# A change to a kernel

A Trainium2 kernel in raw Bass. Each change is traced through the code before it is run; then its result is given, and at the end why.

## The inputs

From the reference program:

~~~python
kernel_name = 'mk_decoder_preln_d4_seqx_r8_1f1ff6'
~~~

The reference program's inputs, by name, type and shape:

~~~text
x: float32 [8, 256, 128]
ctx_1024: float32 [8, 512, 128]
mask_BxSxS2_ik1: int32 [8, 256, 512]
mask_SxS2_ik0: int32 [256, 512]
L0_attn_wq: float32 [128, 1024]
L0_attn_wk_down: float32 [128, 64]
L0_attn_wv_down: float32 [128, 64]
L0_attn_wk_up: float32 [32, 128]
L0_attn_wv_up: float32 [32, 128]
L0_attn_wo: float32 [1024, 128]
L0_xattn_w_q: float32 [128, 128]
L0_xattn_w_k: float32 [128, 128]
L0_xattn_w_v: float32 [128, 128]
L0_xattn_w_o: float32 [128, 128]
L0_ffn_gate_w: float32 [16, 128]
L0_ffn_w1: float32 [16, 128, 512]
L0_ffn_w2: float32 [16, 512, 128]
L1_attn_Wq: float32 [8, 128, 16]
L1_attn_bq: float32 [8, 16]
L1_attn_Wk: float32 [8, 128, 16]
L1_attn_bk: float32 [8, 16]
L1_attn_Wv: float32 [8, 128, 16]
L1_attn_bv: float32 [8, 16]
L1_attn_Wc2q: float32 [8, 16, 8]
L1_attn_bc2q: float32 [8, 8]
L1_attn_Wo: float32 [128, 128]
L1_attn_bo: float32 [128]
L1_attn_g1: float32 [128]
L1_attn_beta1: float32 [128]
L1_attn_g2: float32 [128]
L1_attn_beta2: float32 [128]
L1_attn_W1: float32 [128, 512]
L1_attn_b1: float32 [512]
L1_attn_Wm: float32 [512, 8]
L1_attn_bm: float32 [8]
L1_attn_Wqo: float32 [8, 512]
L1_attn_bqo: float32 [512]
L1_attn_W2: float32 [512, 128]
L1_attn_b2: float32 [128]
L1_xattn_Wq: float32 [128, 128]
L1_xattn_bq: float32 [128]
L1_xattn_Wk: float32 [128, 128]
L1_xattn_bk: float32 [128]
L1_xattn_Wv: float32 [128, 128]
L1_xattn_bv: float32 [128]
L1_xattn_Wo: float32 [128, 128]
L1_xattn_bo: float32 [128]
L1_ffn_gate_query: float32 [16, 128]
L1_ffn_log_temp: float32 []
L1_ffn_w1: float32 [16, 128, 512]
L1_ffn_b1: float32 [16, 512]
L1_ffn_w2: float32 [16, 512, 128]
L1_ffn_b2: float32 [16, 128]
L2_attn_Wq: float32 [128, 1024]
L2_attn_Wkv: float32 [128, 512]
L2_attn_Wo: float32 [1024, 128]
L2_attn_bo: float32 [128]
L2_xattn_Wq: float32 [128, 128]
L2_xattn_bq: float32 [128]
L2_xattn_Wk: float32 [128, 128]
L2_xattn_bk: float32 [128]
L2_xattn_Wv: float32 [128, 128]
L2_xattn_bv: float32 [128]
L2_ffn_gate_w: float32 [8, 128]
L2_ffn_expert_gate: float32 [8, 352, 128]
L2_ffn_expert_up: float32 [8, 352, 128]
L2_ffn_expert_down: float32 [8, 128, 352]
L2_ffn_shared_gate: float32 [352, 128]
L2_ffn_shared_up: float32 [352, 128]
L2_ffn_shared_down: float32 [128, 352]
L3_attn_Wa: float32 [3072, 128]
L3_attn_Wout_w: float32 [128, 1024]
L3_attn_Wout_b: float32 [128]
L3_xattn_Wq: float32 [128, 128]
L3_xattn_bq: float32 [128]
L3_xattn_Wk: float32 [128, 128]
L3_xattn_bk: float32 [128]
L3_xattn_Wv: float32 [128, 128]
L3_xattn_bv: float32 [128]
L3_xattn_Wo: float32 [128, 128]
L3_xattn_bo: float32 [128]
L3_ffn_router_w: float32 [32, 128]
L3_ffn_router_b: float32 [32]
L3_ffn_weights1: float32 [32, 128, 32]
L3_ffn_bias1: float32 [32, 32]
L3_ffn_weights2: float32 [32, 32, 128]
L3_ffn_bias2: float32 [32, 128]
~~~

## The kernel

This version passes the check below. Parts that the changes do not touch are left out, as marked.

~~~python
import concourse.bass as bass
from concourse import mybir
from concourse.alu_op_type import AluOpType as ALU
from contextlib import ExitStack
import struct
import numpy as np
F32 = mybir.dt.float32
BF16 = mybir.dt.bfloat16
I32 = mybir.dt.int32
U32 = mybir.dt.uint32
ACT = mybir.ActivationFunctionType
AX = mybir.AxisListType.X
P = 128
B = 8
S = 256
QT = S // P
# ... lines 17 to 19 left out
QUARTER = 4
# ... lines 21 to 30 left out
        self.sem, self.per_pass = sem, per_pass
# ... lines 32 to 36 left out
    def __init__(self, sem, per_batch, skipped=0):
        self.sem, self.per_batch, self.skipped = sem, per_batch, skipped
def wait_tally(eng, tally, b, k):
    count = (b - tally.skipped) * tally.per_batch + k
    if count > 0:
        eng.wait_ge(tally.sem, count)
Q_SLOTS = (0, 1, 2, 0, 1)
K_SLOTS = (2, 0, 1, 2)
STACK_ROWS = (((0, 1, 1), (24, 2, 1), (48, 0, 1)), ((56, 2, 0), (80, 0, 0), (104, 1, 0)))
MAX_ROWS = (P - 3, 0)
def store_parts(eng, name, dram, parts, stored):
    if name == "q":
        eng.dma_start(dram[0:3].rearrange("i p k -> p i k"), parts[:]).then_inc(stored, 16)
        eng.dma_start(dram[3:5].rearrange("i p k -> p i k"), parts[:, 0:2, :]).then_inc(stored, 16)
    else:
# ... lines 52 to 63 stand in the diff
    def __init__(self, nc, ctx, prefix):
        self.nc, self.ctx, self.prefix, self.used, self.steps = nc, ctx, prefix, [], []
    def __call__(self, name):
        self.used.append(self.ctx.enter_context(self.nc.semaphore(self.prefix + name)))
# ... lines 68 to 74 left out
    def clear(self):
# ... lines 76 to 82 left out
        with self.nc.Block() as block:
            @block.sync
            def _(sp):
                for first, end in runs:
                    sp.sem_clear(range(first, end))
# ... lines 88 to 90 left out
        self.sem = ctx.enter_context(nc.semaphore(name + "_weights_ahead"))
# ... lines 92 to 120 left out
def plan_rows(a, cfg):
    nkc, heads, kd = cfg["kchunks"], cfg["chunks"] * P // cfg["kd"], cfg["kd"]
    if cfg.get("latent"):
        a.take("q_turned", [heads, P])
        a.take("k_up", [kd])
        a.take("v_up", [kd])
        a.take("o_heads", [heads, P])
# ... lines 128 to 155 left out
def attention_cross(nc, x_sb, const, w, cfg, ahead, prologue):
    H, HD, KT = 16, 8, KX // P
# ... lines 158 to 161 left out
    HALF = H // 2
# ... lines 163 to 165 left out
    def put(kind, k, time, phase, batches=range(B)):
# ... lines 167 to 179 left out
    for quarter, time in enumerate((-7, -6, -5, -3)):
        put("stack", quarter, time, END, later)
    put("v", 0, 3, END)
    for half in range(2):
        put("negate", half, HALF * (half + 1) - 1, END)
        put("m", half, HALF * (half + 1) + 1, END)
# ... lines 186 to 196 left out
    order = [o for slot, phase, o in sorted(steps, key=lambda s: s[0:2])]
# ... lines 198 to 202 left out
    EARLY = ("ln_done", "ln_pool", "x_full", "x_out", "q_full", "q_out", "k_full", "k_out", "q_split", "k_split", "q_stored", "k_stored")
    with ExitStack() as ctx:
        sb = lambda n, s, d=F32: ctx.enter_context(nc.sbuf_tensor(cfg["name"] + n, s, d))
        ps = lambda n, s, d=F32: ctx.enter_context(nc.psum_tensor(cfg["name"] + n, s, d))
        sem = Semaphores(nc, ctx, cfg["name"])
# ... lines 208 to 212 left out
        if masked:
            mask_q, mask_k = prologue.masks["q"], prologue.masks["k"]
# ... lines 215 to 222 left out
        rest = {"q": sb("q_rest", [P, S]), "k": sb("k_rest", [P, KX])}
        parts = {"q": sb("q_parts", [P, 3, S], BF16), "k": sb("k_parts", [P, 3, KX], BF16)}
        q_dram = nc.dram_tensor(cfg["name"] + "q_dram", [5, P, S], BF16)
        k_dram = nc.dram_tensor(cfg["name"] + "k_dram", [4, P, KX], BF16)
        stacks = prologue.stacks
        q_stack, k_stack = stacks["q"], stacks["k"]
        v = sb("v", [P, 2, KT, H, 32])
        mx = sb("mx", [P, QT, H])
        mrest = sb("mrest", [P, QT, H])
        mparts = sb("mparts", [P, QT, 8, H], BF16)
        m_rows = sb("m_rows", [P, 2, S], BF16)
        p_ring = sb("p_ring", [P, RING, 2 * BANK])
        oT = sb("oT", [P, GROUPS, S])
        inverse = sb("inverse", [P, QT, H])
        heads_out = sb("heads_out", [P, QT, H, HD])
        headsT = sb("headsT", [P, S])
        ps_s = ps("ps_s", [P, S_SLOTS, 2, BANK])
        ps_t = ps("ps_t", [P, T_BANKS, BANK])
        ps_o = ps("ps_o", [P, 2, S])
        tally = lambda n, per_batch: Tally(sem(n), per_batch, 1 if n in EARLY or n.startswith("stacked") else 0)
        cleared = sem("cleared")
        src_loaded = tally("src_loaded", 16)
        ln_done, ln_pool, biased = tally("ln_done", 3 * QT + 1), tally("ln_pool", 1), tally("biased", 1)
        full = {n: tally(n + "_full", c) for n, c in (("x", 1), ("q", 1), ("k", 1), ("v", 1), ("s", H), ("m", 2), ("t", 2 * H),
                                                     ("norm", 1), ("turned", 1), ("y", 1))}
        out = {n: tally(n + "_out", c) for n, c in (("x", 1), ("q", 1), ("k", 1), ("v", 1), ("s", H), ("m", 2), ("t", 2 * H),
# ... lines 249 to 256 stand in the diff
        def place_in(kind, k):
            return 2 * k[0] + k[1] if kind == "t" else (k if kind in ("s", "m") else 0)
        def wait_full(eng, o):
            wait_tally(eng, full[o[0]], o[2], place_in(o[0], o[1]) + 1)
        def wait_out(eng, o):
            wait_tally(eng, out[o[0]], o[2], place_in(o[0], o[1]) + 1)
        def t_bank(o):
# ... lines 264 to 269 stand in the diff
            x, r, part = whole[name], rest[name], parts[name]
            zero = const["zero"][:].broadcast_to(list(x.shape))
            eng.tensor_tensor(part[:, 0, :], x[:], zero, ALU.add).then_inc(steps.sem, 1)
            wait_tally(eng, steps, b, 1)
            eng.tensor_tensor(r[:], x[:], part[:, 0, :], ALU.subtract).then_inc(steps.sem, 1)
# ... lines 275 to 277 left out
            eng.tensor_tensor(part[:, 2, :], r[:], part[:, 1, :], ALU.subtract).then_inc(steps.sem, 1)
        def load_stack(eng, name, quarter, b):
            stack, dram, stored = (q_stack, q_dram, q_stored) if name == "q" else (k_stack, k_dram, k_stored)
            wait_tally(eng, stored, b, 32)
            load_quarter(eng, name, stack, dram, b % 2, quarter, stacked[quarter].sem)
        with nc.Block() as block:
            @block.sync
            def _(sp):
                if ahead.own:
                    ahead.load(sp)
                for kind, k, b in order:
                    par = b % 2
                    if kind == "ln" and b >= 2:
                        wait_out(sp, ("v", 0, b - 2))
                        sp.dma_start(sources[:, par, :], w["ctxT"][b]).then_inc(src_loaded.sem, 16)
                    if kind == "split_k":
                        wait_tally(sp, k_split, b, 4)
                        store_parts(sp, "k", k_dram, parts["k"], k_stored.sem)
# ... lines 296 to 307 stand in the diff
                        load_stack(sp, "k", k, b)
                        load_stack(sp, "q", k, b)
            @block.gpsimd
            def _(pool):
                for kind, k, b in order:
# ... lines 313 to 322 left out
                    if kind == "split_k":
                        for quarter in stacked:
                            wait_tally(pool, quarter, b, 0)
                        wait_out(pool, ("k", 0, b))
                        split(pool, "k", k_split, b)
                    if kind == "split_q":
                        for quarter in stacked:
                            wait_tally(pool, quarter, b, 0)
                        wait_out(pool, ("q", 0, b))
                        split(pool, "q", q_split, b)
                    if kind == "begin":
                        pool.memset(v[:, 0], 1.0).then_inc(cleared, 1)
                    if kind == "clear":
                        pool.memset(v[:, 1], 1.0).then_inc(cleared, 1)
                        pool.memset(mparts[:], 0.0).then_inc(cleared, 1)
            @block.vector
            def _(dve):
                for o in order:
                    kind, k, b = o
                    par = b % 2
                    if kind == "ln":
                        for t in range(QT):
# ... lines 345 to 351 left out
                    if kind == "ln_rest":
                        wait_tally(dve, ln_pool, b, 1)
                        wait_tally(dve, full["x"], b, 0)
                        for t in range(QT):
                            dve.tensor_scalar(xn[:, t, :], x_sb[:, b * QT + t, :], mean_var[:, t, 0:1], rstd[:, t:t + 1],
                                              ALU.subtract, ALU.mult).then_inc(ln_done.sem, 1)
                    if kind == "begin":
                        ahead.loaded(dve)
                    if kind == "s":
# ... lines 361 to 374 stand in the diff
                        wait_tally(dve, out["s"], b, HALF * (k + 1))
                        if k == 0:
                            wait_tally(dve, full["m"], b, 0)
                            if b == 0:
                                dve.wait_ge(cleared, 3)
                        else:
                            wait_tally(dve, full["m"], b, 1)
                        dve.tensor_scalar(mparts[:, :, 0, hs], mx[:, :, hs], -1.0, None, ALU.mult).then_inc(m_steps.sem, 1)
                        wait_tally(dve, m_steps, b, 4 * k + 1)
                        dve.scalar_tensor_tensor(mparts[:, :, 1, hs], mx[:, :, hs], -1.0, mparts[:, :, 0, hs], ALU.mult,
                                                 ALU.subtract).then_inc(m_steps.sem, 1)
                        dve.scalar_tensor_tensor(mrest[:, :, hs], mx[:, :, hs], -1.0, mparts[:, :, 0, hs], ALU.mult,
                                                 ALU.subtract).then_inc(m_steps.sem, 1)
                        wait_tally(dve, m_steps, b, 4 * k + 3)
                        dve.tensor_tensor(mparts[:, :, 2, hs], mrest[:, :, hs], mparts[:, :, 1, hs], ALU.subtract).then_inc(m_steps.sem, 1)
                    if kind == "v" and qk_bias:
                        wait_full(dve, o)
                        if b < 2:
                            dve.wait_ge(cleared, b + 1)
                        if b >= 2:
                            wait_tally(dve, pv_done, b - 1, 0)
                        for t in range(KT):
                            last = dve.tensor_tensor(v[:, par, t, :, 0:HD],
                                                     s_bank(o)[:, 0, t * P:(t + 1) * P].rearrange("p (h d) -> p h d", h=H),
                                                     b_v[:].rearrange("p (h d) -> p h d", h=H), ALU.add)
                        last.then_inc(out["v"].sem, 1)
                    if kind == "norm":
                        wait_full(dve, o)
                        blocks = s_bank(o).rearrange("p t (h c) -> p t h c", c=32)
# ... lines 404 to 411 left out
                    if kind == "y":
# ... lines 413 to 416 left out
                        dve.tensor_tensor(rows, rows, s_bank(o)[:, 0, 0:S].rearrange("p (t k) -> p t k", t=QT), ALU.add).then_inc(out["y"].sem, 1)
            @block.scalar
            def _(act):
                for o in order:
                    kind, k, b = o
                    par = b % 2
                    if kind == "x":
                        wait_full(act, o)
                        act.activation(xT[:], t_bank(o)[:, 0:S], ACT.Copy).then_inc(out["x"].sem, 1)
                    if kind == "q":
                        wait_full(act, o)
                        wait_tally(act, q_split, b, 0)
                        if qk_bias:
                            act.activation(whole["q"][:], t_bank(o)[:, 0:S], ACT.Identity, bias=b_q[:]).then_inc(out["q"].sem, 1)
                        else:
                            act.activation(whole["q"][:], t_bank(o)[:, 0:S], ACT.Copy).then_inc(out["q"].sem, 1)
                    if kind == "k":
# ... lines 434 to 437 left out
                        if qk_bias:
                            act.activation(whole["k"][:], t_bank(o), ACT.Identity, bias=b_k[:]).then_inc(out["k"].sem, 1)
                        else:
                            act.activation(whole["k"][:], t_bank(o), ACT.Copy).then_inc(out["k"].sem, 1)
                    if kind == "v" and not qk_bias:
                        wait_full(act, o)
                        if b < 2:
                            act.wait_ge(cleared, b + 1)
                        if b >= 2:
                            wait_tally(act, pv_done, b - 1, 0)
                        act.activation(v[:, par, :, :, 0:HD], s_bank(o)[:, 0, :].rearrange("p (t h d) -> p t h d", t=KT, h=H),
                                       ACT.Copy).then_inc(out["v"].sem, 1)
                    if kind == "t":
                        u, j = k
                        wait_full(act, o)
                        read = H * b + u - RING
                        if read >= 0 and j == 0 and u % GH == 0:
                            wait_tally(act, pv_done, 0, read // GH + 1)
                        act.activation(p_ring[:, u % RING, j * BANK:(j + 1) * BANK], t_bank(o), ACT.Exp, scale=scale).then_inc(out["t"].sem, 1)
                    if kind == "m":
# ... lines 458 to 463 stand in the diff
                            wait_tally(act, full["norm"], b, 0)
                        act.activation(oT[:, k, :], outputs(k), ACT.Copy).then_inc(o_done.sem, 1)
                    if kind == "turned":
                        wait_full(act, o)
                        wait_tally(act, full["y"], b, 0)
                        act.activation(headsT[:], t_bank(o)[:, 0:S], ACT.Copy).then_inc(out["turned"].sem, 1)
            @block.tensor
            def _(pe):
                for o in order:
# ... lines 473 to 478 left out
                    if kind == "x":
                        wait_tally(pe, ln_done, b + 1, 0)
                        for t in range(QT):
                            last = pe.transpose(t_bank(o)[:, t * P:(t + 1) * P], xn[:, t, :], const["ident"][:])
                        last.then_inc(full["x"].sem, 1)
                    if kind == "q":
                        wait_out(pe, ("x", 0, b))
                        pe.matmul(t_bank(o)[:, 0:S], w_q, xT[:], start=True, stop=True).then_inc(full["q"].sem, 1)
                    if kind == "k":
# ... lines 488 to 490 left out
                            wait_tally(pe, src_loaded, b - 2, 16)
                        pe.matmul(t_bank(o), w_k, sources[:, par, :], start=True, stop=True).then_inc(full["k"].sem, 1)
                    if kind == "v":
                        for t in range(KT):
# ... lines 495 to 507 stand in the diff
                    if kind == "m":
                        wait_tally(pe, m_steps, b, 4 * (k + 1))
                        for t in range(QT):
                            last = pe.transpose(t_bank(o).bitcast(BF16)[:, t * P:(t + 1) * P],
                                                mparts[:, t, :, :].rearrange("p a h -> p (a h)"), const["ident_bf"][:])
                        last.then_inc(full["m"].sem, 1)
# ... lines 514 to 520 stand in the diff
                            if masked:
                                last = pe.matmul(dst, const["ident_bf"][:], mask_k[:, kt, :], start=False, stop=True)
                        last.then_inc(full["t"].sem, 1)
                    if kind == "values":
                        wait_tally(pe, out["t"], b, 2 * GH * (k + 1))
# ... lines 526 to 534 left out
                    if kind == "norm":
                        wait_tally(pe, o_done, b, GROUPS)
                        for t in range(QT):
                            for g in range(GROUPS):
                                last = pe.transpose(s_bank(o)[:, t, g * P:(g + 1) * P], oT[:, g, t * P:(t + 1) * P], const["ident"][:])
                        last.then_inc(full["norm"].sem, 1)
                    if kind == "turned":
                        wait_out(pe, ("norm", 0, b))
                        for t in range(QT):
                            last = pe.transpose(t_bank(o)[:, t * P:(t + 1) * P], heads_out[:, t].rearrange("p h d -> p (h d)"),
                                                const["ident"][:])
                        last.then_inc(full["turned"].sem, 1)
                    if kind == "y":
                        wait_out(pe, ("turned", 0, b))
                        for t in range(QT):
                            last = pe.matmul(s_bank(o)[:, 0, t * P:(t + 1) * P], headsT[:, t * P:(t + 1) * P], w_o[:, 0, :], start=True, stop=True)
                        last.then_inc(full["y"].sem, 1)
        sem.clear()
class Prologue:
    def __init__(self, nc, ctx, name, ahead, stacks, bias, masks):
        self.name, self.ahead, self.stacks, self.bias = name, ahead, stacks, bias
        self.stacked = [ctx.enter_context(nc.semaphore(f"{name}first_stacked_{j}_")) for j in range(4)]
        self.q_dram = nc.dram_tensor(name + "first_q_dram", [5, P, S], BF16)
        self.k_dram = nc.dram_tensor(name + "first_k_dram", [4, P, KX], BF16)
        self.masks = masks
    def load_stack(self, eng, name, quarter):
        load_quarter(eng, name, self.stacks[name], self.q_dram if name == "q" else self.k_dram, 0, quarter, self.stacked[quarter])
def attention_rows(nc, x_sb, const, w, cfg, ahead, follow, stacks, opening, prologue):
# ... lines 563 to 581 left out
    def put(kind, b, k=0):
        if 0 <= b < B:
            order.append((kind, b, k))
    for u in range(-2 * U, B * U + 2 * U + 1):
        b, part = divmod(u, U)
        first, second = cfg["slots"][part]
# ... lines 588 to 592 left out
        for kind, k, off in first:
# ... lines 594 to 597 left out
        if prologue is not None and 0 <= u - 6 * U < len(FIRST):
            for kind in FIRST[u - 6 * U]:
                order.append((kind, 0, 0))
        if prologue is not None and prologue.masks is not None and u in (3 * U + 1, 4 * U + 1):
# ... lines 602 to 606 left out
        for kind, k, off in second:
# ... lines 608 to 624 left out
    with ExitStack() as ctx:
        sb = lambda n, s, d=F32: ctx.enter_context(nc.sbuf_tensor(name + n, s, d))
        ps = lambda n, s, d=F32: ctx.enter_context(nc.psum_tensor(name + n, s, d))
        sem = Semaphores(nc, ctx, name)
# ... lines 629 to 664 left out
        if prologue is not None:
# ... lines 666 to 671 left out
            if prologue.masks is not None:
# ... lines 673 to 696 left out
        def projected(eng, o):
# ... lines 698 to 702 left out
            elif kind == "k":
                dst = kT[:, par, k * 2:k * 2 + 2, :].rearrange("p c s -> p (c s)")
            elif vcols >= BANK:
# ... lines 706 to 715 left out
        with nc.Block() as block:
            @block.sync
            def _(sp):
                if opening is not None:
                    opening.load(sp, x_sb, ahead)
                elif ahead.own:
# ... lines 722 to 726 left out
                if prologue is not None:
                    if prologue.masks is not None:
                        sp.dma_start(mask_in[:], prologue.masks["in"]["q"]).then_inc(mask_loaded, 16)
                        sp.wait_ge(mask_made, 1)
                        sp.dma_start(mask_in[:], prologue.masks["in"]["k"]).then_inc(mask_loaded, 16)
                    sp.wait_ge(n_split["k"], 4)
                    store_parts(sp, "k", prologue.k_dram, n_parts["k"], n_stored["k"])
                    sp.wait_ge(filled, 4)
                    sp.wait_ge(n_stored["k"], 32)
                    for quarter in range(4):
                        prologue.load_stack(sp, "k", quarter)
                    sp.wait_ge(n_split["q"], 4)
                    store_parts(sp, "q", prologue.q_dram, n_parts["q"], n_stored["q"])
                    sp.wait_ge(n_stored["q"], 32)
                    for quarter in range(4):
                        prologue.load_stack(sp, "q", quarter)
            @block.gpsimd
            def _(pool):
                def split(name):
# ... lines 746 to 749 left out
                    pool.tensor_tensor(r, x, part[:, 0, :], ALU.subtract).then_inc(done, 1)
# ... lines 751 to 753 left out
                    pool.tensor_tensor(part[:, 2, :], r, part[:, 1, :], ALU.subtract).then_inc(done, 1)
# ... lines 755 to 797 left out
            def _(dve):
# ... lines 799 to 802 left out
                for o in order:
# ... lines 804 to 822 left out
                    if kind == "ln_rest":
# ... lines 824 to 826 left out
                        for t in range(QT):
                            dve.tensor_scalar(xn[:, t, :], x_sb[:, b * QT + t, :], mean_var[:, t, 0:1], rstd[:, t:t + 1],
                                              ALU.subtract, ALU.mult).then_inc(ln_done, 1)
# ... lines 830 to 838 left out
                    if kind == "next_mask":
                        dve.wait_ge(mask_loaded, 16 * (k + 1))
                        made_of = prologue.masks["qk"[k]][:]
                        dve.tensor_scalar(made_of.rearrange("p a b -> p (a b)"), mask_in[:], 0.0, MASKED, ALU.is_equal, ALU.mult).then_inc(
                            mask_made, 1)
                    if kind == "next_ln_rest":
                        dve.wait_ge(n_powered, 1)
                        for t in range(QT):
                            dve.tensor_scalar(n_xn[:, t, :], x_sb[:, t, :], n_mean_var[:, t, 0:1], n_rstd[:, t:t + 1],
                                              ALU.subtract, ALU.mult).then_inc(n_steps, 1)
# ... lines 849 to 860 left out
                    elif kind in ("q", "k", "v") and consumer[kind] == "dve":
                        dst, src, took_it = projected(dve, o)
                        dve.tensor_copy(dst, src).then_inc(took_it, 1)
                    if kind == "max":
                        for n, c, j, slot in heads_of(b, k):
                            bank = ps_s[:, n % s_banks, :]
                            dve.wait_ge(s_full, n + 1)
                            if causal:
                                for t in range(QT):
                                    span = bank[:, S * t:S * t + keys_of(t)]
                                    last = dve.tensor_tensor_reduce(span, span, const["causal_min"][:, S - keys_of(t):S], 1.0, -2 * MASKED,
                                                                    ALU.add, ALU.min, accum_out=top[:, slot, j, t:t + 1])
                                last.then_inc(top_done, 1)
                            else:
                                dve.tensor_reduce(top[:, slot, j, :], bank.rearrange("p (t k) -> p t k", t=QT), AX,
                                                  ALU.min).then_inc(top_done, 1)
                    if kind == "turn":
                        for n, c, j, slot in heads_of(b, k):
# ... lines 879 to 897 left out
            def _(act):
                for o in order:
                    kind, b, k = o
                    g = b * C + k
                    if kind == "absorb":
                        act.wait_ge(absorbed, 1)
                        act.activation(w_q[:], ps_s[:, 0, 0:C * P], ACT.Copy, scale=-cfg["scale"]).then_inc(absorb_out, 1)
                    if kind == "x":
                        wait_item(act, o)
                        act.activation(xT[:], item_bank(o)[:, 0:S], ACT.Copy).then_inc(took["act"], 1)
                    if kind == "next_x":
                        wait_item(act, o)
                        act.activation(n_xT[:], item_bank(o)[:, 0:S], ACT.Copy).then_inc(took["act"], 1)
                    if kind in ("next_k", "next_q"):
# ... lines 912 to 914 left out
                        if prologue.bias:
                            if kind == "next_k":
                                prologue.ahead.loaded(act)
                            act.activation(whole[:], src, ACT.Identity, bias=prologue.ahead.tiles["b_" + kind[-1]][:]).then_inc(took["act"], 1)
                        else:
                            act.activation(whole[:], src, ACT.Copy).then_inc(took["act"], 1)
                    if kind in ("q", "k", "v") and consumer[kind] == "act":
                        dst, src, took_it = projected(act, o)
                        act.activation(dst, src, ACT.Copy, scale=cfg["q_scale"] if kind == "q" else 1.0).then_inc(took_it, 1)
                    if kind == "exp":
                        for n, c, j, slot in heads_of(b, k):
# ... lines 926 to 928 left out
                            for t in range(QT):
                                last = act.activation(probs[:, n % P_RING, t, 0:keys_of(t)], ps_s[:, n % s_banks, S * t:S * t + keys_of(t)],
                                                      ACT.Exp, scale=-1.0, bias=top[:, slot, j, t:t + 1],
                                                      accum_out=sums[:, slot, j, t:t + 1])
                            last.then_inc(exp_done, 1)
                    if kind == "turn":
                        for n, c, j, slot in heads_of(b, k):
                            if copy_engine(n) == "act":
# ... lines 937 to 939 left out
                                act.activation(probsT[:, n % T_RING, 0:used], ps_p[:, n % 2, 0:used], ACT.Copy).then_inc(copied["act"], 1)
                    if kind == "spread":
# ... lines 942 to 944 left out
                        act.activation(spread[:, g % 2, :], item_bank(o)[:, 0:S], ACT.Copy).then_inc(took["act"], 1)
            @block.tensor
            def _(pe):
# ... lines 948 to 952 left out
                for o in order:
# ... lines 954 to 974 left out
                    if kind == "next_k":
                        prologue.ahead.loaded(pe)
                        pe.matmul(bank, prologue.ahead.tiles["w_k"], prologue.ahead.tiles["src"][:, 0, :], start=True, stop=True).then_inc(
# ... lines 978 to 983 left out
                    if kind == "next_q":
                        wait_taken(pe, ("next_x", 0, 0))
                        pe.matmul(bank[:, 0:S], prologue.ahead.tiles["w_q"], n_xT[:], start=True, stop=True).then_inc(item_full, 1)
# ... lines 987 to 1056 left out
def attention_masked(nc, x_sb, const, w, name, ahead):
# ... lines 1058 to 1063 left out
    def put(kind, b, k=0):
# ... lines 1065 to 1084 left out
    with ExitStack() as ctx:
        sb = lambda n, s, d=F32: ctx.enter_context(nc.sbuf_tensor(name + n, s, d))
        ps = lambda n, s, d=F32: ctx.enter_context(nc.psum_tensor(name + n, s, d))
        sem = Semaphores(nc, ctx, name)
# ... lines 1089 to 1118 left out
        with nc.Block() as block:
# ... lines 1120 to 1144 left out
            def _(dve):
                for o in order:
# ... lines 1147 to 1160 left out
                    if kind == "ln_rest":
# ... lines 1162 to 1164 left out
                        for t in range(QT):
                            dve.tensor_scalar(xn[:, t, :], x_sb[:, b * QT + t, :], mean_var[:, t, 0:1], rstd[:, t:t + 1],
                                              ALU.subtract, ALU.mult).then_inc(ln_done, 1)
# ... lines 1168 to 1173 left out
                    if kind == "max":
# ... lines 1175 to 1180 left out
                        dve.tensor_reduce(top[:, par, k:k + 1], bank, AX, ALU.min).then_inc(top_done, 1)
# ... lines 1182 to 1190 left out
            def _(act):
                for o in order:
                    kind, b, k = o
                    u, par = b * QT + k, b % 2
                    if kind == "x":
                        wait_item(act, o)
                        act.activation(xT[:], ps_m[:, 0:S], ACT.Copy).then_inc(took["act"], 1)
# ... lines 1198 to 1209 left out
                    if kind == "exp":
# ... lines 1211 to 1213 left out
                        act.activation(probs[:, u % 3, :], ps_s[:, u % 4, :], ACT.Exp, scale=-1.0, bias=top[:, par, k:k + 1],
                                       accum_out=sums[:, par, k:k + 1]).then_inc(exp_done, 1)
                    if kind == "turn":
# ... lines 1217 to 1219 left out
                        act.activation(probsT[:, u % 3, :], ps_p[:, u % 2, :], ACT.Copy).then_inc(copied, 1)
# ... lines 1221 to 1274 left out
    for _ in range(times):
        pe.matmul(bank, const["ones_bf"][:], wide, start=True, stop=True)
def normalize_all(nc, x_sb, xn, xT, const, name, to_dram=(), stored=None, loads=()):
    with ExitStack() as ctx:
        sb = lambda n, s, d=F32: ctx.enter_context(nc.sbuf_tensor(name + n, s, d))
        sem = Semaphores(nc, ctx, name)
# ... lines 1281 to 1287 left out
        with nc.Block() as block:
# ... lines 1289 to 1312 left out
            def _(act):
                for c in range(4 if xT is not None else 0):
                    act.wait_ge(turned, 4 * (c + 1))
                    act.activation(xT[:, c * BANK:(c + 1) * BANK], ps_x[:, c, :], ACT.Copy).then_inc(copied, 1)
# ... lines 1317 to 1326 left out
def ffn_argmax_experts(nc, x_sb, const, w, cfg):
    E, HID = 32, 32
    CH = E * HID // P
    NB = NT * P // BANK
    TB = BANK // P
    N = NB * CH
    LN_PART, H_RING, LAG = NT // 2, 4, 2
    HALF = NT // 2
    BARRED = 1e30
    with ExitStack() as ctx:
        sb = lambda n, s, d=F32: ctx.enter_context(nc.sbuf_tensor(cfg["name"] + n, s, d))
        sem = Semaphores(nc, ctx, cfg["name"])
# ... lines 1339 to 1368 left out
        t_bank = ps[:, 7, :]
        logit_bank = lambda half: ps[:, 4 + 2 * half, 0:HALF * E].rearrange("p (t e) -> p t e", t=HALF)
        with nc.Block() as block:
# ... lines 1372 to 1391 left out
            def _(dve):
# ... lines 1393 to 1411 left out
                def choose(half):
# ... lines 1413 to 1419 left out
                    dve.tensor_reduce(best[:, 0, tiles], logits[:, tiles], AX, ALU.max).then_inc(route, 1)
# ... lines 1421 to 1425 left out
                    dve.tensor_reduce(best[:, 1, tiles], logits[:, tiles], AX, ALU.max).then_inc(route, 1)
# ... lines 1427 to 1437 left out
                for blk in range(NB):
                    dve.wait_ge(t_full, blk + 1)
                    tiles = slice(blk * TB, (blk + 1) * TB)
                    dve.tensor_tensor(x_sb[:, tiles, :], x_sb[:, tiles, :], t_bank.rearrange("p (t d) -> p t d", t=TB), ALU.add).then_inc(
                        x_done, 1)
            @block.scalar
            def _(act):
                for c in range(NB):
                    act.wait_ge(x_turned, TB * (c + 1))
                    act.activation(xT[:, c * BANK:(c + 1) * BANK], ps[:, c, :], ACT.Copy).then_inc(x_copied, 1)
                def chosen(blk):
                    act.wait_ge(oh_full, blk + 1)
                    act.activation(ohT[:, blk * BANK:(blk + 1) * BANK], oh_bank(blk), ACT.Copy).then_inc(oh_out, 1)
# ... lines 1451 to 1471 left out
            def _(pe):
# ... lines 1473 to 1477 left out
                def turn_choice(blk):
                    pe.wait_ge(route, ROUTE * (blk * TB // HALF + 1))
# ... lines 1480 to 1539 left out
def ffn_routed_experts(nc, x_sb, const, w, cfg, follow):
# ... lines 1541 to 1543 left out
    TILE = 2 * P
# ... lines 1545 to 1552 left out
    with ExitStack() as ctx:
        sb = lambda n, s, d=F32: ctx.enter_context(nc.sbuf_tensor(cfg["name"] + n, s, d))
        sem = Semaphores(nc, ctx, cfg["name"])
# ... lines 1556 to 1592 left out
        place_full, placed, zeroed, cleared = sem("place_full"), sem("placed"), sem("zeroed"), sem("cleared")
# ... lines 1594 to 1606 left out
        t_bank = lambda n: ps[:, 4 + n % 2, 0:TILE]
        y_bank = lambda n: ps[:, 6 + n % 2, 0:2 * P]
        with nc.Block() as block:
            @block.sync
            def _(sp):
# ... lines 1612 to 1615 left out
                sp.dma_start(slot_dram.rearrange("(t p) d -> p t d", p=P),
                             zeros[:].rearrange("p (a d) -> p a d", a=1).broadcast_to([P, 2 * SPARE, WIDE])).then_inc(cleared, 16)
                if follow is not None:
                    follow.load(sp)
                def fetch_weights(s):
                    row = sp.value_load(first_row[0:1, s:s + 1], min_val=0, max_val=(E - 1) * P)
                    sp.dma_start(w_e[:, s % W_RING, :], w["w_e"][bass.ds(row, P)]).then_inc(w_in[s % W_RING], 16)
# ... lines 1623 to 1641 left out
            def _(pool):
# ... lines 1643 to 1649 left out
                pool.wait_ge(cleared, 16)
# ... lines 1651 to 1666 left out
            def _(dve):
# ... lines 1668 to 1735 left out
                dve.tensor_reduce(rows_f[:, 0], passed[:], AX, ALU.add).then_inc(table, 1)
# ... lines 1737 to 1894 left out
def ffn_capacity_experts(nc, x_sb, const, w, cfg, follow):
    E, HID = 16, 512
    CAP = int(1.25 * NT * P / E)
    HC = HID // P
    PLACES = E * CAP
    HALF = CAP // 2
    PART, Y_RING, LN_PART = 4, 4, NT // 2
    PT = PLACES // P
    with ExitStack() as ctx:
        sb = lambda n, s, d=F32: ctx.enter_context(nc.sbuf_tensor(cfg["name"] + n, s, d))
        sem = Semaphores(nc, ctx, cfg["name"])
# ... lines 1906 to 1934 left out
        place_full, zeroed, cleared = sem("place_full"), sem("zeroed"), sem("cleared")
# ... lines 1936 to 1944 left out
        t_bank = lambda e: ps[:, 1 + e % 2, 0:CAP]
# ... lines 1946 to 2152 left out
def ffn_choosing_experts(nc, x_sb, const, w, cfg, follow):
    E, HID, CAP, ROUNDS = 16, 512, int(S * 2.0 / 16), 6
# ... lines 2155 to 2160 left out
    with ExitStack() as ctx:
        sb = lambda n, s, d=F32: ctx.enter_context(nc.sbuf_tensor(cfg["name"] + n, s, d))
        sem = Semaphores(nc, ctx, cfg["name"])
# ... lines 2164 to 2221 left out
        with nc.Block() as block:
# ... lines 2223 to 2368 left out
            def _(act):
# ... lines 2370 to 2375 left out
                for r in range(ROUNDS):
# ... lines 2377 to 2381 left out
                    act.activation(pair_exps[:], ps[:, 1, 0:S], ACT.Exp, bias=pair_small[:, 0:1], scale=-1.0,
                                   accum_out=pair_small[:, 1:2]).then_inc(pair_sum, 1)
# ... lines 2384 to 2500 left out
def attention_fidelity(nc, x_sb, y_all, const, w, name, tail_loads, tail_loaded, ahead, follow):
    H, HD, NQ = 8, 16, 8
    PAIRS, GROUPS, RING3 = H // 2, 2, 3
    HALF, TILT, SIN_PART, EPS_COS = 0.5, 0.1, 10.0, 1e-8
# ... lines 2505 to 2513 left out
    def put(kind, b, k=0):
# ... lines 2515 to 2575 left out
    with ExitStack() as ctx:
        sb = lambda n, s, d=F32: ctx.enter_context(nc.sbuf_tensor(name + n, s, d))
        ps = lambda n, s, d=F32: ctx.enter_context(nc.psum_tensor(name + n, s, d))
        sem = Semaphores(nc, ctx, name)
# ... lines 2580 to 2629 left out
        def wide_banks(o):
            first = wide_number[o] % 2 * 2
# ... lines 2632 to 2640 left out
        with nc.Block() as block:
# ... lines 2642 to 2717 left out
            def _(dve):
# ... lines 2719 to 2721 left out
                for o in order:
# ... lines 2723 to 2784 left out
                    if kind == "weigh":
# ... lines 2786 to 2792 left out
                        for a in range(2):
# ... lines 2794 to 2796 left out
                            for t in range(QT):
                                part = work[:, par, h, t * S:(t + 1) * S]
                                last = dve.tensor_tensor_reduce(part, bank[:, t * S:(t + 1) * S], part, 1.0, -2 * MASKED, ALU.add, ALU.min,
                                                                accum_out=top[:, par, h, t:t + 1])
# ... lines 2801 to 3001 left out
    sb = lambda n, s: ctx.enter_context(nc.sbuf_tensor(name + n, s, F32))
    sem = Semaphores(nc, ctx, name)
# ... lines 3004 to 3010 left out
def fidelity_tail(nc, x_sb, y_all, const, t, name, prologue):
    NQ, FC, NB = 8, 4, NT // 4
    TB = NT // NB
    LOADED = 16 * len(t["loads"])
    ROUND = 1.5 * 2.0 ** 23
    with ExitStack() as ctx:
        sb = lambda n, s: ctx.enter_context(nc.sbuf_tensor(name + n, s, F32))
        ps = lambda n, s: ctx.enter_context(nc.psum_tensor(name + n, s, F32))
        sem = t["semaphores"]
# ... lines 3020 to 3026 left out
        qe, qeT, quarter = sb("qe", [P, NT, 32]), sb("qeT", [P, NB, P]), sb("quarter", [P, 1])
# ... lines 3028 to 3035 left out
        cleared, folds, fold_out = sem("cleared"), sem("folds"), sem("fold_out")
# ... lines 3037 to 3046 left out
        STEPS = 2 * TB + 1
        tiles = lambda i: slice(i * TB, (i + 1) * TB)
        row = lambda i: t["rows"][:, i:i + 1, :].broadcast_to([P, TB, P])
        with nc.Block() as block:
# ... lines 3051 to 3081 left out
                pool.wait_ge(t["sem"], LOADED)
# ... lines 3083 to 3107 left out
            def _(dve):
                def statistics(src, which, i):
                    first = (which * NB + i) * STEPS
# ... lines 3111 to 3192 left out
                act.wait_ge(t["sem"], LOADED)
# ... lines 3194 to 3221 left out
                pe.wait_ge(t["sem"], LOADED)
# ... lines 3223 to 3270 left out
def attention_fidelity_layer(nc, x_sb, const, w, cfg, ahead, follow, ctx, make_prologue):
# ... lines 3272 to 3275 left out
    prologue = make_prologue(cross_stacks(nc, ctx, "L1x_"))
    fidelity_tail(nc, x_sb, y_all, const, tail, name + "tail_", prologue)
    return prologue
class Opening:
    def __init__(self, nc, ctx, wide, const, x, const_in):
        names = ("first_rows", "other_rows", "causal_in", "others_in", "causal_ready", "others_ready")
        (self.first_rows, self.other_rows, self.causal_in, self.others_in, self.causal_ready, self.others_ready) = (
            ctx.enter_context(nc.semaphore("opening_" + n)) for n in names)
        self.wide, self.const, self.const_in = wide, const, const_in
# ... lines 3285 to 3304 left out
def decoder(nc, x, out, const_in, layers):
    experts = {"L0f": ffn_capacity_experts, "L1f": ffn_choosing_experts, "L2f": ffn_routed_experts, "L3f": ffn_argmax_experts}
    with ExitStack() as ctx:
        x_sb = ctx.enter_context(nc.sbuf_tensor("x_sb", [P, NT, P], F32))
        kept = {"a": ctx.enter_context(nc.sbuf_tensor("kept_a", [P, KEPT_A], F32)),
                "x": ctx.enter_context(nc.sbuf_tensor("kept_x", [P, KEPT_X], F32))}
# ... lines 3311 to 3327 left out
        const = {n: ctx.enter_context(nc.sbuf_tensor("const_" + n, list(a.shape), BF16 if n in BF16_CONSTS else F32))
                 for n, a in const_in.items()}
# ... lines 3330 to 3335 left out
        for n, name in enumerate(ORDER):
# ... lines 3337 to 3348 left out
            elif name in ROWS:
                if name == "L3a":
                    stacks["L3x"] = cross_stacks(nc, room, "L3x_")
                    masks["L3x"] = {"q": room.enter_context(nc.sbuf_tensor("L3x_mask_q", [P, QT, KX], BF16)),
                                    "k": room.enter_context(nc.sbuf_tensor("L3x_mask_k", [P, KX // P, S], BF16)),
# ... lines 3354 to 3369 left out
        with nc.semaphore("stored") as stored, nc.Block() as block:
# ... lines 3371 to 3418 left out
A=np.ascontiguousarray
def col(a): return A(np.reshape(a,(-1,1)))
def row(a): return A(np.reshape(a,(1,-1)))
# ... lines 3422 to 3512 left out
def kernel(**inputs):
# ... lines 3514 to 3517 left out
    def dram(name, a):
# ... lines 3519 to 3532 left out
~~~

## The check

Each version is built for the chip and then run in the instruction-level simulator with its race detector on. The run must end, and the outputs must be finite and agree with the reference within bounds. A version can fail by a data race, a semaphore race, a deadlock, NaN or inf, wrong values, a read of memory that it has not written, or a refusal by the build. The simulator fills memory that was never written with NaN and refuses most reads of bytes that still belong to an earlier tile. The race detector takes semaphore waits and drains, with what follows from them, as order. Queue order serves between TensorE's matmuls and transposes, except in the row-tile case below; on another engine it does not order a compute instruction's write after an earlier compute instruction's read, whatever the distance. It also counts as data races, when nothing orders them, two engines on one PSUM bank and 32-partition quadrant, reads included; two matmuls from different row tiles of one tiling mode into one bank and quadrant; and two Pool instructions in which different Q7 cores both read or both write the same 16 partitions, the cores being counted from each operand's start partition. A wait on an engine's compute instruction covers its earlier compute instructions. Most reads of SBUF or PSUM bytes last written under another tensor's name are refused, padding included.

## Change 1, to the kernel above

~~~diff
--- before.py
+++ after.py
@@ -52,12 +52,11 @@
         eng.dma_start(dram[1:4].rearrange("i p k -> p i k"), parts[:]).then_inc(stored, 16)
         eng.dma_start(dram[0:1].rearrange("i p k -> p i k"), parts[:, 2:3, :]).then_inc(stored, 16)
 def load_quarter(eng, name, stack, dram, par, quarter, stacked):
-    for odd in range(2):
-        heads = slice(QUARTER * quarter + odd, QUARTER * (quarter + 1), 2)
-        for row, q_slot, k_slot in STACK_ROWS[odd]:
-            slot = q_slot if name == "q" else k_slot
-            eng.dma_start(stack[row:row + 24, par, heads], dram[slot:slot + 3].rearrange("i (d h) k -> (i d) h k", h=16)[:, heads]
-                          ).then_inc(stacked, 16)
+    heads = slice(QUARTER * quarter, QUARTER * (quarter + 1))
+    for row, q_slot, k_slot in STACK_ROWS[quarter % 2]:
+        slot = q_slot if name == "q" else k_slot
+        eng.dma_start(stack[row:row + 24, par, heads], dram[slot:slot + 3].rearrange("i (d h) k -> (i d) h k", h=16)[:, heads]
+                      ).then_inc(stacked, 16)
 def cross_stacks(nc, ctx, name):
     return {n: ctx.enter_context(nc.sbuf_tensor(name + n + "_stack", [P, 2, 16, c], BF16)) for n, c in (("q", S), ("k", KX))}
 class Semaphores:
@@ -249,8 +248,8 @@
                                                    ("norm", 1), ("turned", 1), ("y", 1))}
         q_split, k_split = tally("q_split", 4), tally("k_split", 4)
         q_stored, k_stored = tally("q_stored", 32), tally("k_stored", 32)
-        m_stacked = [tally(f"m_stacked_{j}_", 6 * 16) for j in range(2)]
-        stacked = [tally(f"stacked_{j}_", 12 * 16) for j in range(H // QUARTER)]
+        m_stacked = [tally(f"m_stacked_{j}_", 2 * 16) for j in range(2)]
+        stacked = [tally(f"stacked_{j}_", 6 * 16) for j in range(H // QUARTER)]
         m_steps = tally("m_steps", 8)
         pv_done, o_done = tally("pv_done", GROUPS), tally("o_done", GROUPS)
         inverted = tally("inverted", 1)
@@ -264,6 +263,8 @@
             return ps_t[:, t_place[o] % T_BANKS, :]
         def s_bank(o):
             return ps_s[:, s_place[o] % S_SLOTS]
+        def first_of_pair(k):
+            return HALF * (k // HALF) + k % HALF // 2
         def outputs(g):
             return ps_o[:, g % 2, :]
         def split(eng, name, steps, b):
@@ -296,12 +297,6 @@
                     if kind == "split_q":
                         wait_tally(sp, q_split, b, 4)
                         store_parts(sp, "q", q_dram, parts["q"], q_stored.sem)
-                    if kind == "m":
-                        wait_out(sp, ("m", k, b))
-                        for odd in range(2):
-                            for i in range(3):
-                                sp.dma_start(q_stack[MAX_ROWS[odd] + i:MAX_ROWS[odd] + i + 1, par, HALF * k + odd:HALF * (k + 1):2],
-                                             m_rows[H * i + HALF * k + odd:H * i + HALF * (k + 1):2, k]).then_inc(m_stacked[k].sem, 16)
                     if kind == "stack":
                         if b >= 2:
                             wait_tally(sp, full["t"], b - 2, 2 * QUARTER * (k + 1))
@@ -361,14 +356,14 @@
                         if k == 0:
                             wait_tally(dve, m_steps, b, 0)
                         wait_full(dve, o)
-                        u, t = k // 2, k % 2
+                        first, t = first_of_pair(k), k % 2
                         if masked:
                             for j in range(2):
                                 span = s_bank(o)[:, j, :]
                                 last = dve.tensor_tensor_reduce(span, span, mask_q[:, t, :], 1.0, 2 * MASKED, ALU.add, ALU.max,
-                                                                accum_out=mx[:, t, 2 * u + j:2 * u + j + 1])
+                                                                accum_out=mx[:, t, first + QUARTER * j:first + QUARTER * j + 1])
                         else:
-                            last = dve.tensor_reduce(mx[:, t, 2 * u:2 * u + 2], s_bank(o), AX, ALU.max)
+                            last = dve.tensor_reduce(mx[:, t, first:first + QUARTER + 1:QUARTER], s_bank(o), AX, ALU.max)
                         last.then_inc(out["s"].sem, 1)
                     if kind == "negate":
                         hs = slice(HALF * k, HALF * (k + 1))
@@ -458,6 +453,12 @@
                         wait_full(act, o)
                         wait_tally(act, m_stacked[k], b, 0)
                         act.activation(m_rows[:, k], t_bank(o).bitcast(BF16)[:, 0:S], ACT.Copy).then_inc(out["m"].sem, 1)
+                        wait_out(act, ("m", k, b))
+                        for odd in range(2):
+                            first = HALF * k + QUARTER * odd
+                            act.dma_start(q_stack[MAX_ROWS[odd]:MAX_ROWS[odd] + 3, par, first:first + QUARTER],
+                                         m_rows[0:3 * H, k].rearrange("(i h) q -> i h q", h=H)[:, first:first + QUARTER]
+                                         ).then_inc(m_stacked[k].sem, 16)
                     if kind == "outputs":
                         wait_tally(act, pv_done, b, k + 1)
                         if k == 0:
@@ -495,13 +496,14 @@
                             last = pe.matmul(s_bank(o)[:, 0, t * P:(t + 1) * P], sources[:, par, t * P:(t + 1) * P], w_v, start=True, stop=True)
                         last.then_inc(full["v"].sem, 1)
                     if kind == "s":
-                        if k % QUARTER == 0 and b == 0:
-                            pe.wait_ge(prologue.stacked[k // QUARTER], 12 * 16)
-                        elif k % QUARTER == 0:
-                            wait_tally(pe, stacked[k // QUARTER], b, 12 * 16)
-                        u, t = k // 2, k % 2
+                        for quarter in (k // QUARTER, k // QUARTER + 1):
+                            if k % HALF == 0 and b == 0:
+                                pe.wait_ge(prologue.stacked[quarter], 6 * 16)
+                            elif k % HALF == 0:
+                                wait_tally(pe, stacked[quarter], b, 6 * 16)
+                        first, t = first_of_pair(k), k % 2
                         for j in range(2):
-                            rows, h = slice(j * P // 2, (j + 1) * P // 2), 2 * u + j
+                            rows, h = slice(j * P // 2, (j + 1) * P // 2), first + QUARTER * j
                             last = pe.matmul(s_bank(o)[:, j, :], q_stack[rows, par, h, t * P:(t + 1) * P], k_stack[rows, par, h, :],
                                              start=True, stop=True)
                         last.then_inc(full["s"].sem, 1)
@@ -514,7 +516,7 @@
                     if kind == "t":
                         u, j = k
                         if j == 0 and u % HALF == 0:
-                            wait_tally(pe, m_stacked[u // HALF], b, 6 * 16)
+                            wait_tally(pe, m_stacked[u // HALF], b, 2 * 16)
                         for t in (0, 1):
                             dst, kt = t_bank(o)[:, t * S:(t + 1) * S], 2 * j + t
                             last = pe.matmul(dst, k_stack[:, par, u, kt * P:(kt + 1) * P], q_stack[:, par, u, :], start=True, stop=not masked)
~~~

### Trace

1. The diff in order.
 - `load_quarter`: one layout per quarter (`STACK_ROWS[quarter % 2]`), 3 DMAs instead of 6, four adjacent heads each.
 - Tallies: `m_stacked` goes from 96 to 32 per batch, `stacked` from 192 to 96.
 - `first_of_pair(k)` is new.
 - SP loses the `"m"` block, which held 6 DMAs from `m_rows` into `q_stack`.
 - DVE `"s"`: the `mx` columns become `first` and `first + 4`.
 - ACT `"m"`: gains a wait and 2 DMAs from `m_rows` into `q_stack`, incrementing `m_stacked[k]`.
 - PE `"s"`: waits for two quarters at `k % HALF == 0`; heads become `first + QUARTER * j`.
 - PE `"t"`: the wait becomes `2 * 16`.

2. `load_quarter`. Quarter 0 holds heads 0..3 with rows 0, 24, 48, so 0..71. Quarter 1 holds heads 4..7 with rows 56, 80, 104, so 56..127. Quarters 2 and 3 repeat that. Destination and source are both `[24, 4, C]`. In DRAM, `(i d)` merges because 8 values of d at 16 rows make the 128 rows of one i. The SBUF side has its partitions in dim 0. Three for k and three for q give 6 * 16 = 96. `load_quarter` is also the prologue's loader, so 96 holds for `prologue.stacked` too. The counts agree.

3. Do the scores meet the right layout? `first_of_pair` gives k=0,1 -> 0; k=6,7 -> 3; k=8,9 -> 8; k=14,15 -> 11. The heads at k=0 are 0 and 4, at k=6 they are 3 and 7, and at k=15 they are 11 and 15. The j=0 head lies in an even quarter and uses rows 0..63; j=1 lies in an odd quarter and uses rows 64..127. These match the layouts of step 2. The slice `11:16:4` is columns 11 and 15, two outputs, so the `tensor_reduce` shape holds.

4. PE waits. At k=0 the quarters are 0 and 1; at k=8 they are 2 and 3; at k=4 neither branch is taken, and quarter 1 was already awaited. At k=12 the tuple contains 4, but neither branch indexes with it. The loads stand at times -7, -6, -5 and -3, so waiting for quarter 1 at k=0 adds no visible cycle. The first eight `s` items fill heads 0..7, so `wait_tally(dve, out["s"], b, HALF * (k + 1))` still covers `hs`. No deadlock appears here.

5. Does moving the max rows to ACT lose an order? The old SP queue had waited on `full["t"]` of b - 2. ACT itself runs `wait_full(act, o)` for every `t` of b - 2 before batch b's `m`, so earlier `t` reads of the same `par` are finished. Score reads of batch b use rows 0..63 or 64..127, whereas the max rows are 125..127 for the even quarter and 0..2 for the odd one, so they miss each other. Rewriting `m_rows[:, k]` is preceded by `wait_tally(act, m_stacked[k], b, 0)`, which is b * 32. The added `wait_out(act, ("m", k, b))` orders the DMA after the activation. PE waits for 32, the full count of both DMAs. No race is left by the move.

6. Rows outside the data and maxima must contribute zero in the 128-row `t` matmul. The fills behind `filled` are left out. Whether they depend on head parity cannot be settled from the printed lines.

7. Operands of the new ACT DMA. The destination `q_stack[125:128, par, first:first + 4]` is `[3, 4, 256]` with partitions in dim 0. The source is `m_rows[0:3 * H, k].rearrange("(i h) q -> i h q", h=H)[:, first:first + QUARTER]`. A row of `m_rows` is 2 * 256 = 512 bf16, or 1024 bytes. The pattern is therefore [16 * 512, 3], [512, 4], [1, 256]. Is the second dim a step along the partitions? It is exactly one whole row, and it is not dim 0.

8. The Trainium skill's page "DMA: Bandwidth & Descriptors" states that an SBUF-side DMA pattern whose non-leading dim steps whole partitions builds but mis-addresses: the partition comes from dim 0 alone, and later steps run inside that partition's row. The exemption there is a destination walked through a shape register; this is a static source. The removed code obeyed the rule: for each i, `m_rows[H * i + HALF * k + odd:H * i + HALF * (k + 1):2, k]` had its partition step in dim 0.

9. By hand, k=0, odd=0: first = 0, and i walks partitions 0, 16, 32. For h=0 the bytes are 0..511 of the row, which are right. For h=1 they start at byte 1024, the end of `m_rows` in that partition; h=2 starts at 2048 and h=3 at 3072. With k=1 the start shifts by 512 bytes, and h >= 1 is again past the row. Those bytes belong to whatever is allocated next; `p_ring` is the next declaration. On the first batch the first `m` precedes the `t` items that fill `p_ring`, so the bytes are unwritten or carry another tensor's name. The intended flat reading would be partitions 0..3, 16..19 and 32..35, which is the correct mapping (a * 16 + h), so the fault lies only in the addressing.

10. Could another line catch this? None does: the shapes agree at `[3, 4, 256]`, and the semaphores count completions, not addresses.

11. Weighing. Layout, counts, head pairing and the orders of the moved DMA close. The fill rows are unseen. What remains is the source of the ACT DMA, with its whole-partition step in dim 1. By the stated rule it reads past the end of the `m_rows` row on every batch, first at b=0, k=0. The forecast is a refused read of bytes outside the tensor. The doubt is that a simulator indexing the pattern flat would fetch the intended rows, and then everything traced would agree.

Verdict before the run: it reads memory that it has not written, or goes out of bounds (chance of passing: 42 in 100).

### Result

The version was refused by the build.

~~~text
AssertionError: Cannot rearrange SBTensorHandle or PSumTensorHandle across different partitions
  line 3532, in kernel: decoder(nc, x, out, const_in, layers)
  line 3364, in decoder: attention_cross(nc, x_sb, const, layers[name], dict(ATTENTIONS[name], name=name + "_"), ahead[name],
  line 413, in attention_cross: @block.scalar
  line 460, in _: m_rows[0:3 * H, k].rearrange("(i h) q -> i h q", h=H)[:, first:first + QUARTER]
~~~

## Trying a fix

Steps 7 and 8 found it: the build refuses line 460, the `"(i h) q -> i h q"` view of `m_rows`, whose `h` is a second partition dim. A repair supplies one DMA per i, six per half, and `6 * 16` in tally and wait.

~~~diff
--- before.py
+++ after.py
@@ -249,5 +249,5 @@
         q_split, k_split = tally("q_split", 4), tally("k_split", 4)
         q_stored, k_stored = tally("q_stored", 32), tally("k_stored", 32)
-        m_stacked = [tally(f"m_stacked_{j}_", 2 * 16) for j in range(2)]
+        m_stacked = [tally(f"m_stacked_{j}_", 6 * 16) for j in range(2)]
         stacked = [tally(f"stacked_{j}_", 6 * 16) for j in range(H // QUARTER)]
         m_steps = tally("m_steps", 8)
@@ -457,7 +457,7 @@
                         for odd in range(2):
                             first = HALF * k + QUARTER * odd
-                            act.dma_start(q_stack[MAX_ROWS[odd]:MAX_ROWS[odd] + 3, par, first:first + QUARTER],
-                                         m_rows[0:3 * H, k].rearrange("(i h) q -> i h q", h=H)[:, first:first + QUARTER]
-                                         ).then_inc(m_stacked[k].sem, 16)
+                            for i in range(3):
+                                act.dma_start(q_stack[MAX_ROWS[odd] + i:MAX_ROWS[odd] + i + 1, par, first:first + QUARTER],
+                                              m_rows[H * i + first:H * i + first + QUARTER, k]).then_inc(m_stacked[k].sem, 16)
                     if kind == "outputs":
                         wait_tally(act, pv_done, b, k + 1)
@@ -517,5 +517,5 @@
                         u, j = k
                         if j == 0 and u % HALF == 0:
-                            wait_tally(pe, m_stacked[u // HALF], b, 2 * 16)
+                            wait_tally(pe, m_stacked[u // HALF], b, 6 * 16)
                         for t in (0, 1):
                             dst, kt = t_bank(o)[:, t * S:(t + 1) * S], 2 * j + t
~~~

Each source is now four adjacent partitions of `m_rows` and each destination one partition with four heads, the shapes of the removed SP code without its step of 2. Six increments of 16 meet 96 in both waits, and the ACT order stays. The main risk is the unseen fill: if it places ones and zeros by head parity, the quarter layout gives wrong values. A fill of whole tensors would suit both layouts and seems likelier. Chance of passing: 80 in 100.

The patched version passed the check.

The run confirms that one DMA per i builds and passes with `6 * 16`; the patched version was not run on a chip. This cures the fault, but gives up the merge of the max-row DMAs from six to two per half. "Steps 7 and 8 found it" needs a limit: step 8 said the pattern builds. The forecast's fill was a guess at left-out lines; the pass shows only that it suits the quarter layout.

## Why change 1 failed

The rule that decides the case is the builder's own, as the message puts it: a `rearrange` on an `SBTensorHandle` or `PSumTensorHandle` may not go across different partitions, and here it splits 48 partitions of `m_rows` into i and h. The Trainium skill's DMA page states a related addressing rule: the partition comes from dim 0 alone. The removed SP block was protected because each i had its own DMA, whose partitions were a plain slice of dim 0.

On a chip. The build refuses this version, so no program exists and nothing reaches a chip.

The trace in hindsight. Steps 7 and 8 found the right operand and its second partition dim, but not the builder's rule, which decides the case. Step 8 then went wrong by carrying the page's statement that such a pattern builds and mis-addresses over to this operand. That the library's `rearrange` would also accept the split was assumed without checking. Step 7's list of steps and counts, step 9's byte walk and step 10's "None does" rest on that assumption, and so does step 11's "refused read of bytes outside the tensor".

The call is a named-axis split on an SBUF slice, and it runs while the kernel is being built, so the refusal comes before the DMA is made. The printed kernel gave only a hint of this: its split of a leading dim, `slot_dram.rearrange("(t p) d -> p t d", p=P)`, is on DRAM, and the SBUF rearranges that are printed keep `p` whole. The assertion is not printed in the kernel, but a build refusal belonged in the forecast as a possibility.

The trace named no second fault, and none showed. Step 6 left the fill rows open; the patched version keeps the quarter layout and its values agree, so under the check the unseen fill suits that layout.

To carry over. When a change adds a `rearrange` to an SBUF or PSUM operand, for instance to merge several DMAs into one, check whether it splits the partition dim. This builder refuses that at the call on an `SBTensorHandle` or `PSumTensorHandle`, the types its message names, so for these forecast a build refusal before working out the addresses it would have reached. A hand-built access pattern does not go through `rearrange`, so for it the addressing by dim 0 must still be traced.
